# A change to a kernel

A Trainium2 kernel in raw Bass. Each change is traced through the code before it is run; then its result is given, and at the end why.

## The inputs

From the reference program:

~~~python
kernel_name = 'mk_flamingo_gated_d1_seqx_r2_41d4cf'
~~~

The reference program's inputs, by name, type and shape:

~~~text
x: float32 [4, 2048, 512]
ctx_1024: float32 [4, 77, 512]
mask_1x1xSxS2_ik0: int32 [1, 1, 2048, 77]
g_xattn: float32 [1]
g_ffn: float32 [1]
L0_xattn_wq: float32 [512, 512]
L0_xattn_bq: float32 [512]
L0_xattn_wk: float32 [512, 512]
L0_xattn_bk: float32 [512]
L0_xattn_wv: float32 [512, 512]
L0_xattn_bv: float32 [512]
L0_xattn_wo: float32 [512, 512]
L0_xattn_bo: float32 [512]
L0_ffn_clip_x: float32 [1]
L0_ffn_clip_down: float32 [1]
L0_ffn_w_gate: float32 [1408, 512]
L0_ffn_w_up: float32 [1408, 512]
L0_ffn_w_down: float32 [512, 1408]
~~~

## The kernel

This version passes the check below. Parts that the changes do not touch are left out, as marked.

~~~python
from contextlib import ExitStack
import numpy as np
import concourse.bass as bass
from concourse import mybir
from concourse.alu_op_type import AluOpType as ALU
f32 = mybir.dt.float32
f32r = mybir.dt.float32r
bf16 = mybir.dt.bfloat16
fp16 = mybir.dt.float16
i8 = mybir.dt.int8
i32 = mybir.dt.int32
ACT = mybir.ActivationFunctionType
AX = mybir.AxisListType
B, S, D = 4, 2048, 512
KEYS = 77
H, DK = 16, 32
I = 1408
P = 128
TOK = 4 * P
CH = B * S // TOK
CB = S // TOK
DB = D // P
IB = I // P
HG = P // DK
G = H // HG
GK = HG * KEYS
# ... lines 27 to 33 stand in the diff
PAIRS = -(-IB // 2)
STEP = 256
STEPS = B * S // STEP
def wait(eng, sem, value):
    if not (isinstance(value, int) and value <= 0):
        eng.wait_ge(sem, value)
# ... lines 40 to 42 left out
def at_index(ap, axis, index):
    where = [slice(None)] * len(ap.shape)
    where[axis] = index if isinstance(index, int) else bass.ds(index, 1)
    got = ap[tuple(where)]
    return got if isinstance(index, int) else got.squeeze(axis)
def build(nc, x, ctx, mask, g_xattn, g_ffn, wq, bq, wk, bk, wv, bv, wo, bo, clip_x, clip_down,
          w_gate, w_up, w_down, out):
    stack = ExitStack()
    with stack:
        def sem(name):
            return stack.enter_context(nc.semaphore(name))
# ... lines 54 to 56 left out
        def place(at, *tensors):
            made = []
            for name, shape, dt in tensors:
                made.append(nc.alloc_sbuf_tensor_at(name, shape, dt, offset=at))
# ... lines 61 to 67 stand in the diff
            ("gates", [P, 4], f32),
            ("wsc", [P, 2, IB], f32),
            ("sd", [P, DB], f32),
            ("stat2", [P, 3, CH * 4], f32),
            ("rstd2", [P, CH * 4], f32),
# ... lines 73 to 79 stand in the diff
        att_at = w_at + 2 * 2 * DB * I
        (raw, wi8, Kbd, WqT_hi, WqT_lo, WoT_hi, WoT_lo, Vb, at) = place(
            att_at,
            ("raw", [P, I], f32), ("wi8", [P, I], i8),
# ... lines 84 to 93 stand in the diff
        qT_at = at
        qT_hi, qT_lo, at = place(at, ("qT_hi", [P, DB, TOK], f32r), ("qT_lo", [P, DB, TOK], f32r))
# ... lines 96 to 106 stand in the diff
            ("mx", [P, 2, 8], f32), ("rs", [P, 2, H], f32), ("ri", [P, 2, H], f32),
            ("r2", [P, 2, H], f32), ("units", [P, H], f32))
        assert at <= USABLE, at
        Kimg, kimg_end = place(w_at, ("Kimg", [P, B, 2, G, GK], f32r))
# ... lines 111 to 122 stand in the diff
        hs, hs_end = place(w_end + 4 * IB * STEP, ("hs", [P, 2, IB, STEP], f32))
        xqT, _ = place(hs_end, ("xqT", [P, 2, DB, TOK], bf16))
        x2, _ = place(x2_at, ("x2", [P, CH * 4, D], f32))
        raw_d, wi8_d, wbf_d, _ = place(x2_at + (CH - 2) * 4 * 4 * D, ("raw_d", [P, I], f32), ("wi8_d", [P, I], i8),
                                       ("wbf_d", [P, I], bf16))
        hl, hi8, _ = place(w_end, ("hl", [P, 3, IB, STEP], f32), ("hi8", [P, 2, IB, STEP], i8))
        hq, y, sdrow, ones, _ = place(w_at, ("hq", [P, 2, IB, STEP], bf16), ("y", [P, 2, 2, D], f32),
                                      ("sdrow", [P, D], f32), ("ones", [P, P], f32))
        sdiag, _ = place(w_at + 2 * 2 * IB * STEP, ("sdiag", [P, D], f32))
# ... lines 132 to 138 stand in the diff
        x_out = out.rearrange("b s d -> (b s) d").rearrange("(c p j) d -> c p j d", p=P, j=4)
# ... lines 140 to 156 stand in the diff
        raw_in, w_step, w_bytes, w_int, w_in = map(sem, ("raw_in", "w_step", "w_bytes", "w_int", "w_in"))
        b1_step, b1_pow, b1_red, xq_scaled = map(sem, ("b1_step", "b1_pow", "b1_red", "xq_scaled"))
        x2_in, xq_step, xq_made, xqt_go, xqt_in = map(
            sem, ("x2_in", "xq_step", "xq_made", "xqt_go", "xqt_in"))
        gu_mm, sil_made, h_made, h_max = map(sem, ("gu_mm", "sil_made", "h_made", "h_max"))
# ... lines 162 to 168 left out
        def slot(c, n):
            return c % n
        def tiles_of(t, n):
            return slice(t, t + n) if isinstance(t, int) else bass.ds(t, n)
        def heads(ap):
            return ap.rearrange("p g (h k) -> p g h k", k=KEYS)
        def by_head(ap, pitch=KP):
            return ap.rearrange("p (h k) -> p h k", k=pitch)[:, :, :KEYS]
        def by_tile(ap):
            return ap.rearrange("p (j t) -> p j t", t=P)
        def image_of(b):
            return (b + B - 1) % B
        LN1 = 7
        WS = 4
        GROUPS = [(0, 4), (4, 8), (8, IB)]
# ... lines 184 to 194 stand in the diff
                    sp.dma_start(raw[:, k * D:(k + 1) * D], rows).then_inc(raw_in, 16)
            def load_down(d):
                rows = at_index(w_down.rearrange("(d p) i -> d p i", p=P), 0, d)
# ... lines 198 to 210 left out
            sp.dma_start(bv_sb[:], bv.partition_broadcast(KEYS)).then_inc(small_in, 16)
            sp.dma_start(bo_sb[:], bo.partition_broadcast(P)).then_inc(small_in, 16)
            for n, one in enumerate((g_xattn, g_ffn, clip_x, clip_down)):
                sp.dma_start(gates[:, n:n + 1], one.partition_broadcast(P)).then_inc(small_in, 16)
            sp.dma_start(swo[:], by_block(wo)).then_inc(wo_in, 16)
# ... lines 216 to 267 stand in the diff
                        wait(sp, gu_mm, IB * (c - 1))
# ... lines 269 to 272 left out
            def store_h(c, then=lambda: None):
                for n, (a, b) in enumerate(GROUPS):
                    sp.wait_ge(h_made, IB * c + b)
                    for s in range(2):
                        sp.dma_start(at_index(h_dram, 0, 2 * c + s)[:, a:b, :],
# ... lines 278 to 284 stand in the diff
            load_x2(1)
            def transpose_down(d):
                sp.wait_ge(w_int, IB + d + 1)
                sp.dma_start_transpose(Wd_T[:, :, d * P:(d + 1) * P], wbf_d[:]).then_inc(w_in, 16)
# ... lines 289 to 338 left out
        def _(pool):
# ... lines 340 to 345 left out
            nc.gpsimd.memset(Kimg[:].rearrange("p b a g k -> p (b a g k)").bitcast(i32), 0).then_inc(zero_made, 1)
            for n, value in enumerate((-0.5, 1.5, EPS)):
# ... lines 348 to 364 stand in the diff
                wait(pool, xn_made, 4 * c)
                nc.gpsimd.tensor_tensor(y1[:], ve1[:], fixed[:, 0, :], ALU.pow).then_inc(ln1_step, 1)
                pool.wait_ge(ln1_step, n + 1)
                nc.gpsimd.tensor_tensor(t1[:], y1[:], y1[:], ALU.mult).then_inc(ln1_step, 1)
# ... lines 369 to 373 left out
                nc.gpsimd.tensor_tensor(t1[:], t1[:], fixed[:, 1, :], ALU.add).then_inc(ln1_step, 1)
                pool.wait_ge(ln1_step, n + 5)
                nc.gpsimd.tensor_tensor(r1[:], t1[:], y1[:], ALU.mult).then_inc(ln1_step, 1)
                pool.wait_ge(ln1_step, n + 6)
# ... lines 378 to 384 stand in the diff
                nc.gpsimd.tensor_tensor(fd[:], e[:, :, :FOLD], e[:, :, FOLD:], ALU.add).then_inc(folded, 1)
            def normalise(c, j):
                pool.wait_ge(ri_made, 4 * c + j + 1)
                nc.gpsimd.tensor_tensor(r2[:, j % 2, :], ri[:, j % 2, :], units[:], ALU.mult).then_inc(ri_scaled, 1)
                pool.wait_ge(ri_scaled, 4 * c + j + 1)
                pr = by_head(Pr[:, j, :])
                nc.gpsimd.tensor_tensor(pr, pr, r2[:, j % 2, :].unsqueeze(2).to_broadcast([P, H, KEYS]),
# ... lines 392 to 403 stand in the diff
                fold(c, 0)
                normalise(c, 0)
                scale1(c + 1)
                for j in range(1, 4):
                    fold(c, j)
                    p_low(c, j - 1)
# ... lines 410 to 417 stand in the diff
            for j in range(1, 4):
# ... lines 419 to 437 left out
        def _(pe):
# ... lines 439 to 471 left out
            for b in range(B):
                psum = take()[:KEYS, :]
                for kb in range(DB):
                    last = nc.tensor.matmul(psum, ctxT[:, kb, b * KEYS:(b + 1) * KEYS], WvT[:, kb, :],
                                            start=(kb == 0), stop=(kb == DB - 1))
                last.then_inc(set_mm, 1)
            pe.wait_ge(wo_in, 16)
            transposed(swo, P, DB)
            def transpose_x(c, a, b):
# ... lines 481 to 491 stand in the diff
                    last.then_inc(xt_mm, 1)
            def queries(c):
                for m in range(DB):
                    for kb in range(DB):
# ... lines 496 to 498 left out
                        last = three(work[:, m, :], WqT_hi[:, kb, ms], WqT_lo[:, kb, ms],
                                     xnT_hi[:, kb, :], xnT_lo[:, kb, :], kb == 0, kb == DB - 1)
                    last.then_inc(q_mm, 1)
            def scores(c, half):
                j, hh = half // 2, half % 2
# ... lines 504 to 537 stand in the diff
                        pe.wait_ge(o_lo, 4 * c + kb + 1)
                    last = three(work[:, j, :], oT_hi[:, j, kb, :], oT_lo[:, j, kb, :],
                                 WoT_hi[:, kb, :], WoT_lo[:, kb, :], kb == 0, kb == DB - 1)
                last.then_inc(y_mm, 1)
            def turn(c):
# ... lines 543 to 555 stand in the diff
                scores(c, 7)
                project(c - 1, 2)
                transpose_x(c + 1, 0, 2)
                project(c - 1, 3)
                transpose_x(c + 1, 2, DB)
                queries(c + 1)
            def last_turn(c):
                scores(c, 0)
                scores(c, 1)
                values(c - 1, 0)
# ... lines 566 to 573 stand in the diff
                scores(c, 6)
                project(c - 1, 1)
                scores(c, 7)
# ... lines 577 to 580 left out
            for half in range(6):
                scores(0, half)
            transpose_x(1, 0, DB)
# ... lines 584 to 595 stand in the diff
                n = 2 * (it % 3)
                return [work[:, n, :], work[:, n + 1, :]] if n < 4 else [score[:, 0, :], score[:, 1, :]]
            def gate_up(c, half, it):
# ... lines 599 to 601 left out
                for k, psum in enumerate(pair_of(it)):
                    for kb in range(DB):
                        last = nc.tensor.matmul(psum, W_T[:, k, kb, it * P:(it + 1) * P], xqT[:, half, kb, :],
# ... lines 605 to 637 left out
        def _(act):
            nc_a = nc.scalar
            act.wait_ge(small_in, 128)
# ... lines 641 to 658 stand in the diff
                    nc_a.activation(xn[:, j, :], x_of(c)[:, j, :], ACT.Copy,
                                    accum_out=ls1[:, 0, j:j + 1]).then_inc(ln1_sum, 1)
            def ln1_means(c):
# ... lines 662 to 668 stand in the diff
                                    accum_out=ls1[:, 1, j:j + 1]).then_inc(ln1_sq, 1)
            def ln1_variance(c):
                act.wait_ge(ln1_sq, 4 * c + 4)
# ... lines 672 to 679 stand in the diff
            for kb in range(DB):
                act.wait_ge(set_mm, 13 + kb)
                nc_a.activation(WqT_hi[:, kb, :], work[:, kb, :], ACT.Copy).then_inc(set_hi, 1)
# ... lines 683 to 709 left out
            def exps(c, j):
                act.wait_ge(s_sub, 8 * c + 2 * j + 2)
                nc_a.activation(by_head(Pr[:, j, :]), by_head(Pr[:, j, :]), ACT.Exp,
# ... lines 713 to 726 stand in the diff
                    wait(act, ln2_max, c)
                    act.wait_ge(ln2_mean, c + 1)
                for j in range(a, b):
                    t = tiles_of(4 * c + j, 1)
                    nc_a.activation(dv[:, j, :], x_of(c)[:, j, :], ACT.Square, bias=stat2[:, 0, t],
                                    scale=-1.0, accum_out=stat2[:, 1, t]).then_inc(ln2_dev, 1)
            def weight_units(block_no, parts, scale_to):
                act.wait_ge(w_step, WS * block_no + 1)
# ... lines 735 to 741 stand in the diff
                cut = count // 2
                for k in range(2):
                    part = slice(k * cut, (k + 1) * cut)
                    s = k if parts == 2 else 0
                    nc_a.activation(to[:, part], src[:, part], ACT.Copy, scale=wam[:, 2, s:s + 1]).then_inc(w_bytes, 1)
            def weight_cast(block_no, count, src, to):
# ... lines 748 to 793 stand in the diff
                o_high(c - 1, 0)
# ... lines 795 to 801 left out
                exps(c, 2)
# ... lines 803 to 809 stand in the diff
            for m in range(DB):
# ... lines 811 to 816 left out
            p_high(0, 0)
# ... lines 818 to 832 stand in the diff
            p_high(0, 3)
# ... lines 834 to 855 stand in the diff
                nc_a.activation(dv[:, j, :], x_of(c)[:, j, :], ACT.Square, bias=stat2[:, 0, t],
                                scale=-1.0, accum_out=stat2[:, 1, t]).then_inc(ln2_dev, 1)
            act.wait_ge(b1_step, 2)
            nc_a.activation(rstd2[:], newt[:, 0, :], ACT.Sqrt).then_inc(b1_pow, 1)
# ... lines 860 to 898 left out
        def _(dve):
# ... lines 900 to 922 left out
            for m in range(DB):
                dve.wait_ge(set_hi, 5 + m)
                for j in range(HG):
                    rows = slice(j * DK, (j + 1) * DK)
                    cols = slice(j * KEYS, (j + 1) * KEYS)
                    last = v.scalar_tensor_tensor(
                        Kimg[rows, :, 1, m, cols],
                        work[rows, m, :B * KEYS].rearrange("p (b k) -> p b k", k=KEYS),
                        bk_sb[rows, m:m + 1], Kimg[rows, :, 0, m, cols].bitcast(f32), ALU.add, ALU.subtract)
                last.then_inc(set_ev, 1)
# ... lines 933 to 944 stand in the diff
            clear_pads(4)
# ... lines 946 to 954 left out
            def softmax(c, half):
                n, j, hh = half % 2, half // 2, half % 2
                src = heads(score[:, 2 * n:2 * n + 2, :GK])
                m8 = mx[:, n, :].rearrange("p (g h) -> p g h", g=2)
                dve.wait_ge(s_mm, 8 * c + half + 1)
                wait(dve, s_sub, 8 * c + half - 1)
                v.tensor_reduce(m8, src, AX.X, ALU.max).then_inc(s_max, 1)
                dve.wait_ge(s_max, 8 * c + half + 1)
                wait(dve, p_lo, 4 * c + j - 3)
                dst = Pr[:, j, hh * 2 * HG * KP:(hh + 1) * 2 * HG * KP].rearrange(
                    "p (g h k) -> p g h k", g=2, k=KP)[:, :, :, :KEYS]
                v.tensor_tensor(dst, src, m8.unsqueeze(3).to_broadcast([P, 2, HG, KEYS]),
                                ALU.subtract).then_inc(s_sub, 1)
# ... lines 968 to 980 left out
            def o_low(c, g):
                dve.wait_ge(o_hi, 4 * c + g + 1)
                v.tensor_tensor(oT_lo[:, :, g, :], by_tile(work[:, g, :]), oT_hi[:, :, g, :].bitcast(f32),
                                ALU.subtract).then_inc(o_lo, 1)
# ... lines 985 to 996 stand in the diff
                dve.wait_ge(raw_in, 32 * block_no + 32)
                wait(dve, w_bytes, 2 * block_no)
                whole = src[:, :parts * per_part].rearrange("p (a k) -> p a k", a=parts)
                v.tensor_reduce(wam[:, 0, :parts], whole, AX.X, ALU.max, apply_absolute_value=True).then_inc(w_step, 1)
# ... lines 1001 to 1007 stand in the diff
                o_low(c - 1, 1)
                softmax(c, 2)
                o_low(c - 1, 2)
# ... lines 1011 to 1018 stand in the diff
                softmax(c, 6)
                softmax(c, 7)
                residual(c - 1, 2)
                sums(c, 2)
                x_low(c + 1, 0, 2)
# ... lines 1024 to 1033 stand in the diff
                q_low(c + 1, 2)
                q_low(c + 1, 3)
            def last_turn(c):
# ... lines 1037 to 1044 stand in the diff
                o_low(c - 1, 3)
                softmax(c, 4)
# ... lines 1047 to 1075 left out
            weight_peaks(0, 2, D, raw)
# ... lines 1077 to 1086 stand in the diff
            for g in range(G):
                o_low(c, g)
            def last_maximum(j):
                dve.wait_ge(ln2_dev, 4 * c + j + 1)
# ... lines 1091 to 1218 left out
def kernel(**inputs):
# ... lines 1220 to 1223 left out
    for name in _INS:
        a = np.ascontiguousarray(inputs[name])
        arrays[f"in_{name}"] = a
        args.append(nc.dram_tensor(f"in_{name}", a.shape, mybir.dt.from_np(a.dtype), kind="ExternalInput").ap())
    args.append(nc.dram_tensor("out_x", (B, S, D), f32, kind="ExternalOutput").ap())
# ... lines 1229 to 1231 left out
~~~

## The check

Each version is built for the chip and then run in the instruction-level simulator with its race detector on. The run must end, and the outputs must be finite and agree with the reference within bounds. A version can fail by a data race, a semaphore race, a deadlock, NaN or inf, wrong values, a read of memory that it has not written, or a refusal by the build. The simulator fills memory that was never written with NaN and refuses most reads of bytes that still belong to an earlier tile. The race detector takes semaphore waits and drains, with what follows from them, as order. Queue order serves between TensorE's matmuls and transposes, except in the row-tile case below; on another engine it does not order a compute instruction's write after an earlier compute instruction's read, whatever the distance. It also counts as data races, when nothing orders them, two engines on one PSUM bank and 32-partition quadrant, reads included; two matmuls from different row tiles of one tiling mode into one bank and quadrant; and two Pool instructions in which different Q7 cores both read or both write the same 16 partitions, the cores being counted from each operand's start partition. A wait on an engine's compute instruction covers its earlier compute instructions. Most reads of SBUF or PSUM bytes last written under another tensor's name are refused, padding included.

## Change 1, to the kernel above

~~~diff
--- before.py
+++ after.py
@@ -27,7 +27,12 @@
 KP = 78
 HKP = H * KP
 FOLD = KP // 2
+PB = -(-H * KEYS // P)
+PARTS = [(h, r) for h in range(H) for r in range(h * KEYS // P, ((h + 1) * KEYS - 1) // P + 1)]
+NP = len(PARTS)
 P_UNIT = float(2 ** 15)
+V_TOP = float(2 ** 14)
+V_TINY = float(2.0 ** -90)
 EPS = 1e-5
 QMAX = 127.0
 MASKED = -float(2 ** 60)
@@ -61,7 +66,7 @@
                 at += -(-int(np.prod(shape[1:])) * size[dt] // 32) * 32
             return [*made, at]
         (ident, identb, bq_sb, gates, wsc, sd, stat2, rstd2, gm, gmr, scl, hmax,
-         newt, ve2, wam, fixed, small_end) = place(
+         newt, ve2, wam, fixed, vm, vmb, small_end) = place(
             base,
             ("ident", [P, P], f32), ("identb", [P, P], bf16),
             ("bq_sb", [P, DB], f32),
@@ -73,7 +78,7 @@
             ("gm", [P, 2], f32), ("gmr", [P, 2], f32), ("scl", [P, 8], f32),
             ("hmax", [P, CH, PAIRS], f32),
             ("newt", [P, 2, CH * 4], f32), ("ve2", [P, CH * 4], f32),
-            ("wam", [P, 3, 2], f32), ("fixed", [P, 3, 4], f32))
+            ("wam", [P, 3, 2], f32), ("fixed", [P, 3, 4], f32), ("vm", [P, 4], f32), ("vmb", [P, KEYS], f32))
         w_at = small_end
         W_T, Wd_T, w_end = place(w_at, ("W_T", [P, 2, DB, I], bf16), ("Wd_T", [P, IB, D], bf16))
         x2_at = (USABLE - CH * 4 * D * 4) // 64 * 64
@@ -84,10 +89,10 @@
             ("Kbd", [P, 2, G, GK], f32r),
             ("WqT_hi", [P, DB, D], f32r), ("WqT_lo", [P, DB, D], f32r),
             ("WoT_hi", [P, DB, D], f32r), ("WoT_lo", [P, DB, D], f32r),
-            ("Vb", [KEYS, 3, D], bf16))
+            ("Vb", [P, 2, NP * DK], fp16))
         wbf, _ = place(att_at, ("wbf", [P, I], bf16))
         PT_at = at
-        PT_hi, PT_lo, at = place(at, ("PT_hi", [P, H, TOK], fp16), ("PT_lo", [P, H, TOK], fp16))
+        PT_hi, PT_lo, at = place(at, ("PT_hi", [P, PB, TOK], fp16), ("PT_lo", [P, PB, TOK], fp16))
         xnT_at = at
         xnT_hi, xnT_lo, at = place(at, ("xnT_hi", [P, DB, TOK], f32r), ("xnT_lo", [P, DB, TOK], f32r))
         oT_hi, oT_lo, _ = place(xnT_at, ("oT_hi", [P, 4, DB, P], f32r), ("oT_lo", [P, 4, DB, P], f32r))
@@ -96,11 +101,11 @@
         Pr_at = at
         Pr, at = place(at, ("Pr", [P, 4, HKP], f32))
         dv, _ = place(Pr_at, ("dv", [P, 4, D], f32))
-        Ph, Pl, fd, at = place(at, ("Ph", [P, H * P], fp16), ("Pl", [P, H * P], fp16),
+        Ph, Pl, fd, at = place(at, ("Ph", [P, 2, PB * P], fp16), ("Pl", [P, 2, PB * P], fp16),
                                ("fd", [P, H, FOLD], f32))
         xn_at = at
         (xn, xs, maskb, bo_sb, ls1, ve1, y1, t1, r1, ls2, mx, rs, ri, r2, units, at) = place(
-            at, ("xn", [P, 4, D], f32), ("xs", [P, 3, 4, D], f32), ("maskb", [P, S // P, KEYS], bf16),
+            at, ("xn", [P, 4, D], f32), ("xs", [P, 4, 4, D], f32), ("maskb", [P, S // P, KEYS], bf16),
             ("bo_sb", [P, D], f32),
             ("ls1", [P, 4, 4], f32), ("ve1", [P, 4], f32), ("y1", [P, 4], f32),
             ("t1", [P, 4], f32), ("r1", [P, 4], f32), ("ls2", [P, 4], f32),
@@ -111,12 +116,13 @@
         assert kimg_end == att_at + 4 * I + I + 4 * 2 * G * GK
         swk, swv, swq, _ = place(PT_at, ("swk", [P, DB, D], f32), ("swv", [P, DB, D], f32),
                                  ("swq", [P, DB, D], f32))
-        v_three, v_rest, _ = place(PT_at, ("v_three", [KEYS, B, 3, D], bf16), ("v_rest", [KEYS, B, D], f32))
+        Vimg, _ = place(PT_at, ("Vimg", [P, B, 2, NP * DK], fp16))
         swo, sctx, bk_sb, bv_sb, _ = place(Pr_at, ("swo", [P, DB, D], f32), ("sctx", [KEYS, B, D], f32),
                                            ("bk_sb", [P, DB], f32), ("bv_sb", [KEYS, D], f32))
         WkT, WvT, _ = place(qT_at, ("WkT", [P, DB, D], f32), ("WvT", [P, DB, D], f32))
-        ctxT, _ = place(xnT_at, ("ctxT", [P, DB, B * KEYS], f32))
-        v_sb, _ = place(xn_at + 4 * (1 + 2) * 4 * D, ("v_sb", [KEYS, B, D], f32))
+        ctxT, _ = place(xnT_at + 2 * 4 * D, ("ctxT", [P, DB, B * KEYS], f32))
+        v_sb, v_two, _ = place(xn_at + 4 * (1 + 2) * 4 * D, ("v_sb", [KEYS, B, D], f32),
+                               ("v_two", [KEYS, B, 2, D], fp16))
         mask_i, _ = place(xn_at, ("mask_i", [P, S // P, KEYS], i32))
         xq_i8, xq, sil, _ = place(w_end, ("xq_i8", [P, 4, D], i8), ("xq", [P, 4, D], bf16),
                                   ("sil", [P, 2, TOK], f32))
@@ -132,7 +138,8 @@
         work = stack.enter_context(nc.psum_tensor("work", [P, 4, 512], f32))
         score = stack.enter_context(nc.psum_tensor("score", [P, 4, 512], f32))
         kimg_dram = nc.dram_tensor("kimg_dram", [P, B, 2 * G * GK], f32, kind="Internal").ap()
-        v_dram = nc.dram_tensor("v_dram", [KEYS, B, 3, D], bf16, kind="Internal").ap()
+        v_dram = nc.dram_tensor("v_dram", [P, B, 2 * NP * DK], fp16, kind="Internal").ap()
+        vm_dram = nc.dram_tensor("vm_dram", [KEYS], f32, kind="Internal").ap()
         x2_dram = nc.dram_tensor("x2_dram", [CH, P, 4, D], f32, kind="Internal").ap()
         h_dram = nc.dram_tensor("h_dram", [STEPS, P, IB, STEP], f32, kind="Internal").ap()
         x_in = x.rearrange("b s d -> (b s) d").rearrange("(c p j) d -> c p j d", p=P, j=4)
@@ -140,17 +147,20 @@
         wk_in, wv_in, wq_in, wo_in, ctx_in = map(sem, ("wk_in", "wv_in", "wq_in", "wo_in", "ctx_in"))
         small_in, mask_in, const_made, zero_made = map(sem, ("small_in", "mask_in", "const_made", "zero_made"))
         set_mm, set_hi, set_ev, gates_made = map(sem, ("set_mm", "set_hi", "set_ev", "gates_made"))
-        kimg_out, v_out, v_split, maskb_made, pad_made = map(
-            sem, ("kimg_out", "v_out", "v_split", "maskb_made", "pad_made"))
-        x_loaded, k_loaded, v_loaded, x2_stored, x2_last = map(
-            sem, ("x_loaded", "k_loaded", "v_loaded", "x2_stored", "x2_last"))
+        kimg_out, v_out, v_split, v_step, vm_out, vm_in, v_placed, maskb_made, pad_made = map(
+            sem, ("kimg_out", "v_out", "v_split", "v_step", "vm_out", "vm_in", "v_placed", "maskb_made", "pad_made"))
+        vzero = sem("vzero")
+        k_loaded, v_loaded, x2_stored = map(sem, ("k_loaded", "v_loaded", "x2_stored"))
+        x_loaded = [sem(f"x_loaded{n}") for n in range(4)]
         ln1_sum, ln1_mean, ln1_sq, ln1_var, ln1_step, xn_made = map(
             sem, ("ln1_sum", "ln1_mean", "ln1_sq", "ln1_var", "ln1_step", "xn_made"))
         xt_mm, xt_hi, xt_lo = map(sem, ("xt_mm", "xt_hi", "xt_lo"))
         q_mm, q_hi, q_lo = map(sem, ("q_mm", "q_hi", "q_lo"))
         s_mm, s_max, s_sub, exp_made, folded, sum_made, ri_made, ri_scaled, p_made = map(
             sem, ("s_mm", "s_max", "s_sub", "exp_made", "folded", "sum_made", "ri_made", "ri_scaled", "p_made"))
-        p_hi, p_lo, pt_go, pt_hi_in, pt_lo_in = map(sem, ("p_hi", "p_lo", "pt_go", "pt_hi_in", "pt_lo_in"))
+        p_hi, p_lo, pt_go = map(sem, ("p_hi", "p_lo", "pt_go"))
+        pt_hi_in = [sem(f"pt_hi_in{n}") for n in range(2)]
+        pt_lo_in = [sem(f"pt_lo_in{n}") for n in range(2)]
         o_mm, o_hi, o_lo = map(sem, ("o_mm", "o_hi", "o_lo"))
         y_mm, x_biased, x2_made = map(sem, ("y_mm", "x_biased", "x2_made"))
         ln2_mean, ln2_dev, ln2_max = map(sem, ("ln2_mean", "ln2_dev", "ln2_max"))
@@ -184,11 +194,12 @@
         @block.sync
         def _(sp):
             def load_x(c):
-                sp.dma_start(at_index(xs, 1, slot(c, 3)), at_index(x_in, 0, c)).then_inc(x_loaded, 16)
-            def batch_of(c):
-                return c // CB
-            def load_v(c):
-                sp.dma_start(Vb[:], at_index(v_dram, 1, image_of(batch_of(c)))).then_inc(v_loaded, 16)
+                sp.dma_start(xs[:, c % 4], x_in[c]).then_inc(x_loaded[c % 4], 16)
+            def store_x2(c):
+                sp.wait_ge(x2_made, 4 * (c + 1))
+                sp.dma_start(x2_dram[c], xs[:, c % 4]).then_inc(x2_stored, 16)
+            def load_v(b):
+                sp.dma_start(Vb[:].rearrange("p n d -> p (n d)"), v_dram[:, image_of(b)]).then_inc(v_loaded, 16)
             def load_gate_up(i):
                 for k, w in enumerate((w_gate, w_up)):
                     rows = at_index(w.rearrange("(i p) d -> i p d", p=P), 0, i)
@@ -216,52 +227,69 @@
             load_x(0)
             sp.dma_start(mask_i[:].rearrange("p (c j) k -> p c (j k)", j=4),
                          mask.rearrange("a b (c p j) k -> p (a b c) (j k)", p=P, j=4)).then_inc(mask_in, 16)
-            sp.wait_ge(x_loaded, 16)
+            sp.wait_ge(x_loaded[0], 16)
             load_x(1)
             sp.wait_ge(set_hi, 8)
             sp.wait_ge(set_ev, 20)
             sp.dma_start(kimg_dram, Kimg[:].rearrange("p b a g k -> p b (a g k)").bitcast(f32)).then_inc(kimg_out, 16)
-            sp.wait_ge(v_split, 6)
-            sp.dma_start(v_dram, v_three[:]).then_inc(v_out, 16)
+            sp.wait_ge(v_step, 1)
+            sp.dma_start(vm_dram.rearrange("(k a) -> k a", a=1), vm[:KEYS, 0:1]).then_inc(vm_out, 16)
+            sp.wait_ge(vm_out, 16)
+            sp.dma_start(vmb[:], vm_dram.partition_broadcast(P)).then_inc(vm_in, 16)
+            sp.wait_ge(v_split, 3)
+            sp.wait_ge(vzero, 1)
+            for n, (h, r) in enumerate(PARTS):
+                a, b = max(h * KEYS, r * P), min((h + 1) * KEYS, (r + 1) * P)
+                sp.dma_start(Vimg[a - r * P:b - r * P, :, :, n * DK:(n + 1) * DK],
+                             v_two[a - h * KEYS:b - h * KEYS, :, :, h * DK:(h + 1) * DK]).then_inc(v_placed, 16)
             sp.wait_ge(kimg_out, 16)
             load_gate_up(0)
+            sp.wait_ge(v_placed, 16 * NP)
+            images = Vimg[:].rearrange("p b n d -> p b (n d)")
+            sp.dma_start(Vb[:].rearrange("p n d -> p (n d)"), images[:, image_of(0)]).then_inc(v_loaded, 16)
+            sp.dma_start(v_dram, images).then_inc(v_out, 16)
+            load_x(2)
+            load_x(3)
             sp.wait_ge(v_out, 16)
-            load_v(0)
             def transpose_p(c, j, part):
                 src, dst, made, landed = ((Ph, PT_hi, p_hi, pt_hi_in), (Pl, PT_lo, p_lo, pt_lo_in))[part]
                 sp.wait_ge(made, 4 * c + j + 1)
                 if j == 0 and part == 0:
                     wait(sp, o_mm, 4 * c)
                 sp.sem_inc(pt_go, 1)
-                sp.dma_start_transpose(dst[:, :, j * P:(j + 1) * P], src[:]).then_inc(landed, 16)
+                sp.dma_start_transpose(dst[:, :, j * P:(j + 1) * P], src[:, j % 2, :]).then_inc(landed[j % 2], 16)
             def transpose_gate_up(i):
                 sp.wait_ge(w_int, i + 1)
                 sp.sem_inc(pt_go, 1)
                 into = W_T[:, :, :, i * P:(i + 1) * P] if isinstance(i, int) else W_T[:, :, :, bass.ds(i * P, P)]
                 sp.dma_start_transpose(into.rearrange("p a b k -> p (a b) k"), wbf[:, :2 * D]).then_inc(w_in, 16)
-            def turn(c, next_raw=False, weights_in=False, first=False):
-                if not first:
-                    if next_raw:
-                        sp.wait_ge(w_in, 16 * c)
-                        load_gate_up(c)
+            def turn(c):
+                if c >= 2:
+                    store_x2(c - 2)
+                if 1 <= c < IB:
+                    sp.wait_ge(w_in, 16 * c)
+                    load_gate_up(c)
+                if 2 <= c < CH - 2:
+                    sp.wait_ge(ln2_dev, 4 * (c - 1))
+                    sp.wait_ge(x2_stored, 16 * (c - 1))
+                    load_x(c + 2)
+                if c and c % CB == 0:
                     sp.wait_ge(o_mm, 4 * c)
-                    load_v(c)
+                    load_v(c // CB)
                 for j in range(4):
                     transpose_p(c, j, 0)
                     transpose_p(c, j, 1)
-                if weights_in:
+                if c < IB:
                     transpose_gate_up(c)
-            turn(0, weights_in=True, first=True)
-            turn(1, True, True)
-            with sp.Fori(2, IB) as c:
-                turn(c, True, True)
-            with sp.Fori(IB, CH) as c:
+            for c in range(CH):
                 turn(c)
+            store_x2(CH - 2)
             def load_x2(c):
                 sp.dma_start(x2[:, tiles_of(4 * c, 4), :], at_index(x2_dram, 0, c)).then_inc(x2_in, 16)
             sp.wait_ge(x2_stored, 16 * (CH - 1))
             sp.wait_ge(o_mm, 4 * CH)
             load_x2(0)
+            store_x2(CH - 1)
             def transpose_xq(c, half):
                 for j in range(4):
                     if j == 0:
@@ -278,7 +306,7 @@
                                      hs[:, s, a:b, :]).then_inc(h_stored[n], 16)
                     if n == 0:
                         then()
-            sp.wait_ge(x2_last, 16)
+            sp.wait_ge(x2_stored, 16 * CH)
             sp.wait_ge(ln2_max, CH + 3)
             sp.wait_ge(x2_in, 16)
             transpose_xq(0, 0)
@@ -348,17 +376,7 @@
                 nc.gpsimd.memset(fixed[:, n, :], value).then_inc(pad_made, 1)
             nc.gpsimd.memset(units[:], P_UNIT).then_inc(pad_made, 1)
             for padded in (Ph, Pl):
-                nc.gpsimd.memset(padded[:].bitcast(bf16), 0.0).then_inc(pad_made, 1)
-            pool.wait_ge(set_ev, 24)
-            nc.gpsimd.tensor_scalar(v_sb[:], v_sb[:], 1.0 / P_UNIT, 0.0, ALU.mult, ALU.add).then_inc(v_split, 1)
-            rest = v_sb
-            for n in range(3):
-                pool.wait_ge(v_split, 2 * n + 1)
-                nc.gpsimd.tensor_copy(v_three[:, :, n, :], rest[:]).then_inc(v_split, 1)
-                if n < 2:
-                    pool.wait_ge(v_split, 2 * n + 2)
-                    nc.gpsimd.tensor_tensor(v_rest[:], rest[:], v_three[:, :, n, :], ALU.subtract).then_inc(v_split, 1)
-                    rest = v_rest
+                nc.gpsimd.memset(padded[:].rearrange("p n k -> p (n k)").bitcast(bf16), 0.0).then_inc(pad_made, 1)
             def scale1(c):
                 n = LN1 * c
                 pool.wait_ge(ln1_var, c + 1)
@@ -378,7 +396,15 @@
                 nc.gpsimd.tensor_tensor(ls1[:, 3, :], ls1[:, 2, :], r1[:], ALU.mult).then_inc(ln1_step, 1)
             pool.wait_ge(pad_made, 4)
             scale1(0)
-            pool.wait_ge(gates_made, 3)
+            pool.wait_ge(set_mm, 28)
+            nc.gpsimd.memset(Vimg[:].rearrange("p b n d -> p (b n d)").bitcast(bf16), 0.0).then_inc(vzero, 1)
+            pool.wait_ge(v_step, 5)
+            nc.gpsimd.tensor_scalar(v_sb[:], v_sb[:], vm[:KEYS, 2:3], 0.0, ALU.mult, ALU.add).then_inc(v_split, 1)
+            pool.wait_ge(v_split, 1)
+            nc.gpsimd.tensor_copy(v_two[:, :, 0, :], v_sb[:]).then_inc(v_split, 1)
+            pool.wait_ge(v_split, 2)
+            nc.gpsimd.tensor_tensor(v_two[:, :, 1, :], v_sb[:], v_two[:, :, 0, :], ALU.subtract).then_inc(v_split, 1)
+            pool.wait_ge(gates_made, 4)
             def fold(c, j):
                 pool.wait_ge(exp_made, 4 * c + j + 1)
                 e = Pr[:, j, :].rearrange("p (h k) -> p h k", k=KP)
@@ -392,12 +418,13 @@
                                         ALU.mult).then_inc(p_made, 1)
             def p_low(c, j):
                 pool.wait_ge(p_hi, 4 * c + j + 1)
-                wait(pool, pt_lo_in, 16 * (4 * c + j))
-                nc.gpsimd.tensor_tensor(by_head(Pl[:], P), by_head(Pr[:, j, :]), by_head(Ph[:], P),
-                                        ALU.subtract).then_inc(p_lo, 1)
+                wait(pool, pt_lo_in[j % 2], 16 * (2 * c + j // 2))
+                n = j % 2
+                nc.gpsimd.tensor_tensor(by_head(Pl[:, n, :H * KEYS], KEYS), by_head(Pr[:, j, :]),
+                                        by_head(Ph[:, n, :H * KEYS], KEYS), ALU.subtract).then_inc(p_lo, 1)
             def bias(c):
                 pool.wait_ge(xn_made, 4 * c + 4)
-                xc = at_index(xs, 1, slot(c, 3))
+                xc = xs[:, c % 4]
                 nc.gpsimd.tensor_tensor(xc, xc, bo_sb[:].unsqueeze(1).to_broadcast([P, 4, D]),
                                         ALU.add).then_inc(x_biased, 1)
             def turn(c):
@@ -410,8 +437,7 @@
                     normalise(c, j)
                 p_low(c, 3)
                 bias(c)
-            turn(0)
-            with pool.Fori(1, CH - 1) as c:
+            for c in range(CH - 1):
                 turn(c)
             c = CH - 1
             normalise(c, 0)
@@ -481,11 +507,12 @@
                 if a == 0:
                     pe.wait_ge(xn_made, 4 * c + 4)
                 for kb in range(a, b):
-                    if isinstance(c, int) and c == 0:
+                    if c == 0:
                         pe.wait_ge(set_ev, 25 + kb)
-                    if isinstance(c, int) and c == 1:
+                    elif c == 1:
                         pe.wait_ge(q_lo, 1 + kb)
-                    wait(pe, x2_made, 4 * c - 7 + kb)
+                    else:
+                        pe.wait_ge(x2_made, 4 * c - 7 + kb)
                     for j in range(4):
                         last = nc.tensor.transpose(work[:, kb, j * P:(j + 1) * P],
                                                    xn[:, j, kb * P:(kb + 1) * P], ident[:])
@@ -504,34 +531,48 @@
                 if half < 2:
                     pe.wait_ge(q_lo, 4 * c + 2 * half + 2)
                 if half == 0:
-                    pe.wait_ge(k_loaded, 16 * c) if not isinstance(c, int) or c > 0 else pe.wait_ge(set_ev, 20)
+                    pe.wait_ge(k_loaded, 16 * (c // CB)) if c >= CB else pe.wait_ge(set_ev, 20)
                 wait(pe, s_sub, 8 * c + half - 1)
-                keys = Kimg[:, image_of(0)] if isinstance(c, int) and c == 0 else Kbd
+                keys = Kimg[:, image_of(0)] if c < CB else Kbd
                 for b in range(2):
                     g = 2 * hh + b
                     psum = score[:, 2 * (half % 2) + b, :GK]
                     js = slice(j * P, (j + 1) * P)
                     three(psum, qT_hi[:, g, js], qT_lo[:, g, js], keys[:, 0, g, :], keys[:, 1, g, :], True, False)
-                    m = at_index(maskb, 1, 4 * slot(c, CB) + j)
+                    m = maskb[:, 4 * (c % CB) + j]
                     last = nc.tensor.matmul(psum.rearrange("p (h k) -> p h k", k=KEYS), identb[:],
                                             m.unsqueeze(1).to_broadcast([P, HG, KEYS]), start=False, stop=True)
                 last.then_inc(s_mm, 1)
-            PASSES = [(0, PT_hi), (1, PT_hi), (2, PT_hi), (0, PT_lo), (1, PT_lo)]
-            def values(c, g, after_queries=True):
-                if g == 0:
-                    pe.wait_ge(v_loaded, 16 * c + 16)
-                    pe.wait_ge(pt_hi_in, 64 * c + 64)
-                    pe.wait_ge(pt_lo_in, 64 * c + 64)
+            PASSES = [(0, PT_hi), (1, PT_hi), (0, PT_lo)]
+            def values(c, half, after_queries=True):
+                groups = (2 * half, 2 * half + 1)
+                if half == 0:
+                    pe.wait_ge(v_loaded, 16 * (c // CB) + 16)
+                    for n in range(2):
+                        pe.wait_ge(pt_hi_in[n], 32 * c + 32)
+                        pe.wait_ge(pt_lo_in[n], 32 * c + 32)
                 if after_queries:
-                    pe.wait_ge(q_lo, 4 * c + 5 + g)
+                    pe.wait_ge(q_lo, 4 * c + 6 + 2 * half)
                 else:
-                    pe.wait_ge(x2_made, 4 * c + g - 3)
-                for n, (piece, pt) in enumerate(PASSES):
+                    pe.wait_ge(x2_made, 4 * c + 2 * half - 2)
+                columns = []
+                for j in range(HG):
+                    column = []
+                    for g in groups:
+                        pairs = [(piece, pt, n, r) for piece, pt in PASSES
+                                 for n, (h, r) in enumerate(PARTS) if h == HG * g + j]
+                        column += [(g, pair, n == 0, n == len(pairs) - 1) for n, pair in enumerate(pairs)]
+                    columns.append(column)
+                left = {g: sum(one[0] == g for column in columns for one in column) for g in groups}
+                for turn_of in range(max(map(len, columns))):
                     for j in range(HG):
-                        h = HG * g + j
-                        last = nc.tensor.matmul(work[j * DK:(j + 1) * DK, g, :], Vb[:, piece, h * DK:(h + 1) * DK],
-                                                pt[:KEYS, h, :], start=(n == 0), stop=(n == len(PASSES) - 1))
-                last.then_inc(o_mm, 1)
+                        if turn_of < len(columns[j]):
+                            g, (piece, pt, n, r), first, last = columns[j][turn_of]
+                            made = nc.tensor.matmul(work[j * DK:(j + 1) * DK, g, :], Vb[:, piece, n * DK:(n + 1) * DK],
+                                                    pt[:, r, :], start=first, stop=last)
+                            left[g] -= 1
+                            if left[g] == 0:
+                                made.then_inc(o_mm, 1)
             def project(c, j):
                 for kb in range(DB):
                     if j == 0:
@@ -543,13 +584,11 @@
                 scores(c, 0)
                 scores(c, 1)
                 values(c - 1, 0)
+                scores(c, 2)
                 values(c - 1, 1)
-                scores(c, 2)
-                values(c - 1, 2)
-                values(c - 1, 3)
                 scores(c, 3)
+                scores(c, 4)
                 project(c - 1, 0)
-                scores(c, 4)
                 scores(c, 5)
                 project(c - 1, 1)
                 scores(c, 6)
@@ -566,8 +605,6 @@
                 scores(c, 2)
                 values(c - 1, 1)
                 scores(c, 3)
-                values(c - 1, 2)
-                values(c - 1, 3)
                 scores(c, 4)
                 project(c - 1, 0)
                 scores(c, 5)
@@ -584,12 +621,11 @@
             scores(0, 6)
             scores(0, 7)
             queries(1)
-            turn(1)
-            with pe.Fori(2, CH - 1) as c:
+            for c in range(1, CH - 1):
                 turn(c)
             last_turn(CH - 1)
-            for g in range(G):
-                values(CH - 1, g, after_queries=False)
+            for half in range(2):
+                values(CH - 1, half, after_queries=False)
             for j in range(4):
                 project(CH - 1, j)
             def pair_of(it):
@@ -641,18 +677,13 @@
             nc_a.activation(gates[:, 2:4], gates[:, 2:4], ACT.Sigmoid).then_inc(gates_made, 1)
             nc_a.activation(gates[:, 0:2], gates[:, 0:2], ACT.Tanh).then_inc(gates_made, 1)
             def x_of(c):
-                return at_index(xs, 1, slot(c, 3))
-            def load_x(c):
-                act.dma_start(at_index(xs, 1, slot(c, 3)), at_index(x_in, 0, c)).then_inc(x_loaded, 16)
-            def load_k(c):
+                return xs[:, c % 4]
+            def load_k(b):
                 act.dma_start(Kbd[:].rearrange("p a g k -> p (a g k)").bitcast(f32),
-                              at_index(kimg_dram, 1, image_of(c // CB))).then_inc(k_loaded, 16)
-            def store_x2(c, stored=x2_stored):
-                act.wait_ge(x2_made, 4 * (c + 1))
-                act.dma_start(at_index(x2_dram, 0, c), x_of(c)).then_inc(stored, 16)
+                              kimg_dram[:, image_of(b)]).then_inc(k_loaded, 16)
             def ln1_sums(c):
-                act.wait_ge(x_loaded, 16 * c + 16)
-                if isinstance(c, int) and c == 0:
+                act.wait_ge(x_loaded[c % 4], 16 * (c // 4) + 16)
+                if c == 0:
                     act.wait_ge(maskb_made, 1)
                 wait(act, xt_mm, 4 * c)
                 for j in range(4):
@@ -662,7 +693,7 @@
                 act.wait_ge(ln1_sum, 4 * c + 4)
                 nc_a.activation(ls1[:, 2, :], ls1[:, 0, :], ACT.Copy, scale=-1.0 / D).then_inc(ln1_mean, 1)
             def ln1_squares(c, a, b):
-                if a == 0 and isinstance(c, int):
+                if a == 0:
                     act.wait_ge(ln1_mean, c + 1)
                 for j in range(a, b):
                     nc_a.activation(xn[:, j, :], x_of(c)[:, j, :], ACT.Square, bias=ls1[:, 2, j:j + 1],
@@ -672,8 +703,7 @@
                 nc_a.activation(ve1[:], ls1[:, 1, :], ACT.Identity, bias=fixed[:, 2, 0:1],
                                 scale=1.0 / D).then_inc(ln1_var, 1)
             def norm1(c):
-                if isinstance(c, int):
-                    act.wait_ge(ln1_step, LN1 * c + LN1)
+                act.wait_ge(ln1_step, LN1 * c + LN1)
                 for j in range(4):
                     nc_a.activation(xn[:, j, :], x_of(c)[:, j, :], ACT.Identity, bias=ls1[:, 3, j:j + 1],
                                     scale=r1[:, j:j + 1]).then_inc(xn_made, 1)
@@ -713,14 +743,15 @@
                                 scale=DK ** -0.5).then_inc(exp_made, 1)
             def p_high(c, j):
                 act.wait_ge(p_made, 4 * c + j + 1)
-                wait(act, pt_hi_in, 16 * (4 * c + j))
-                nc_a.activation(by_head(Ph[:], P), by_head(Pr[:, j, :]), ACT.Copy).then_inc(p_hi, 1)
+                wait(act, pt_hi_in[j % 2], 16 * (2 * c + j // 2))
+                wait(act, p_lo, 4 * c + j - 1)
+                nc_a.activation(by_head(Ph[:, j % 2, :H * KEYS], KEYS), by_head(Pr[:, j, :]), ACT.Copy).then_inc(p_hi, 1)
             def o_high(c, g):
                 act.wait_ge(o_mm, 4 * c + g + 1)
                 nc_a.activation(oT_hi[:, :, g, :], by_tile(work[:, g, :]), ACT.Copy).then_inc(o_hi, 1)
             def mean2(c):
-                t = tiles_of(4 * c, 4)
-                nc_a.activation(stat2[:, 0, t], ls2[:], ACT.Copy, scale=1.0 / D).then_inc(ln2_mean, 1)
+                act.wait_ge(x2_made, 4 * c + 4)
+                nc_a.activation(stat2[:, 0, 4 * c:4 * c + 4], ls2[:], ACT.Copy, scale=1.0 / D).then_inc(ln2_mean, 1)
             def deviations(c, a, b):
                 if a == 0:
                     act.wait_ge(p_lo, 4 * c + 6)
@@ -735,7 +766,7 @@
                 nc_a.activation(wam[:, 1, :parts], wam[:, 0, :parts], ACT.Copy, scale=1.0 / QMAX).then_inc(w_step, 1)
                 nc_a.activation(scale_to, wam[:, 0, :parts], ACT.Copy, scale=1.0 / QMAX).then_inc(w_step, 1)
             def gate_up_units(i):
-                weight_units(i, 2, wsc[:, :, i] if isinstance(i, int) else wsc[:, :, bass.ds(i, 1)].squeeze(2))
+                weight_units(i, 2, wsc[:, :, i])
             def weight_bytes(block_no, parts, count, src, to):
                 act.wait_ge(w_step, WS * block_no + 4)
                 wait(act, w_int, block_no)
@@ -748,46 +779,40 @@
                 act.wait_ge(w_bytes, 2 * block_no + 2)
                 wait(act, w_in, 16 * block_no)
                 nc_a.activation(to[:, :count], src[:, :count], ACT.Copy).then_inc(w_int, 1)
-            def turn(c, weights=False, next_load=True):
+            def turn(c):
                 ln1_sums(c + 1)
                 o_high(c - 1, 0)
                 ln1_means(c + 1)
                 o_high(c - 1, 1)
-                act.wait_ge(ln1_mean, c + 2)
                 exps(c, 0)
                 ln1_squares(c + 1, 0, 1)
                 o_high(c - 1, 2)
-                ln1_squares(c + 1, 1, 2)
                 o_high(c - 1, 3)
-                ln1_squares(c + 1, 2, 4)
+                ln1_squares(c + 1, 1, 4)
                 ln1_variance(c + 1)
                 exps(c, 1)
-                act.wait_ge(ln1_step, LN1 * (c + 1) + LN1)
                 p_high(c, 0)
                 norm1(c + 1)
                 exps(c, 2)
                 p_high(c, 1)
                 exps(c, 3)
-                load_k(c + 1)
+                if c % CB == CB - 1:
+                    act.wait_ge(s_mm, 8 * c + 8)
+                    load_k(c // CB + 1)
                 x_high(c + 1, 0, DB)
-                store_x2(c - 1)
                 mean2(c - 1)
                 p_high(c, 2)
                 deviations(c - 1, 0, 2)
                 q_high(c + 1, 0)
                 deviations(c - 1, 2, 4)
-                if next_load:
-                    act.wait_ge(ln2_dev, 4 * c)
-                    act.wait_ge(x2_stored, 16 * c)
-                    load_x(c + 2)
-                if weights:
+                if c < IB:
                     gate_up_units(c)
                 q_high(c + 1, 1)
                 p_high(c, 3)
-                if weights:
+                if c < IB:
                     weight_bytes(c, 2, 2 * D, raw, wi8)
                 q_high(c + 1, 2)
-                if weights:
+                if c < IB:
                     weight_cast(c, 2 * D, wi8, wbf)
                 q_high(c + 1, 3)
             def last_turn(c):
@@ -803,7 +828,6 @@
                 p_high(c, 2)
                 exps(c, 3)
                 p_high(c, 3)
-                store_x2(c - 1)
                 mean2(c - 1)
                 deviations(c - 1, 0, 4)
             x_high(0, 0, DB)
@@ -818,15 +842,11 @@
             exps(0, 1)
             norm1(1)
             p_high(0, 1)
-            act.wait_ge(v_split, 6)
-            load_x(2)
             exps(0, 2)
             x_high(1, 0, DB)
             p_high(0, 2)
             q_high(1, 0)
             exps(0, 3)
-            act.wait_ge(kimg_out, 16)
-            load_k(1)
             q_high(1, 1)
             gate_up_units(0)
             weight_bytes(0, 2, 2 * D, raw, wi8)
@@ -834,22 +854,15 @@
             q_high(1, 2)
             weight_cast(0, 2 * D, wi8, wbf)
             q_high(1, 3)
-            turn(1, True)
-            with act.Fori(2, IB) as c:
-                turn(c, True)
-            with act.Fori(IB, CH - 2) as c:
+            for c in range(1, CH - 1):
                 turn(c)
-            turn(CH - 2, next_load=False)
             c = CH - 1
             last_turn(c)
             for g in range(G):
                 o_high(c, g)
             act.wait_ge(ln2_max, c)
             for j in range(4):
-                if j == 3:
-                    store_x2(c, x2_last)
-                else:
-                    act.wait_ge(x2_made, 4 * c + j + 1)
+                act.wait_ge(x2_made, 4 * c + j + 1)
                 t = slice(4 * c + j, 4 * c + j + 1)
                 nc_a.activation(stat2[:, 0, t], ls2[:, j:j + 1], ACT.Copy, scale=1.0 / D).then_inc(ln2_mean, 1)
                 act.wait_ge(ln2_mean, c + j + 1)
@@ -933,12 +946,26 @@
             for b in range(B):
                 dve.wait_ge(set_mm, 21 + b)
                 v.tensor_tensor(v_sb[:, b, :], work[:KEYS, b, :], bv_sb[:], ALU.add).then_inc(set_ev, 1)
+            dve.wait_ge(set_ev, 24)
+            v.tensor_reduce(vm[:KEYS, 0:1], v_sb[:].rearrange("k b d -> k (b d)"), AX.X, ALU.max,
+                            apply_absolute_value=True).then_inc(v_step, 1)
             for kb in range(DB):
                 dve.wait_ge(set_hi, 9 + kb)
                 v.tensor_tensor(WoT_lo[:, kb, :], work[:, kb, :], WoT_hi[:, kb, :].bitcast(f32),
                                 ALU.subtract).then_inc(set_ev, 1)
             dve.wait_ge(gates_made, 2)
             v.tensor_scalar(bo_sb[:], bo_sb[:], gates[:, 0:1], None, ALU.mult).then_inc(gates_made, 1)
+            dve.wait_ge(vm_in, 16)
+            v.tensor_reduce(vm[:, 1:2], vmb[:], AX.X, ALU.max).then_inc(v_step, 1)
+            dve.wait_ge(v_step, 2)
+            v.tensor_scalar(vm[:, 1:2].bitcast(i32), vm[:, 1:2].bitcast(i32), 0x7F800000, None,
+                            ALU.bitwise_and).then_inc(v_step, 1)
+            dve.wait_ge(v_step, 3)
+            v.tensor_scalar(vm[:, 3:4], vm[:, 1:2], V_TINY, 1.0 / V_TOP, ALU.max, ALU.mult).then_inc(v_step, 1)
+            dve.wait_ge(v_step, 4)
+            v.reciprocal(vm[:, 2:3], vm[:, 3:4]).then_inc(v_step, 1)
+            v.tensor_scalar(gates[:, 0:1], gates[:, 0:1], vm[:, 3:4], 1.0 / P_UNIT,
+                            ALU.mult, ALU.mult).then_inc(gates_made, 1)
             def clear_pads(tiles):
                 pads = Pr[:, :tiles, :].rearrange("p j (h k) -> p (j h) k", k=KP)[:, :, KEYS:]
                 v.memset(pads, 0.0).then_inc(pad_made, 1)
@@ -985,12 +1012,12 @@
             def residual(c, j):
                 dve.wait_ge(y_mm, 4 * c + j + 1)
                 dve.wait_ge(x_biased, c + 1)
-                xt = at_index(xs, 1, slot(c + 3, 3))[:, j, :]
+                xt = xs[:, c % 4, j, :]
                 v.scalar_tensor_tensor(xt, work[:, j, :], gates[:, 0:1], xt, ALU.mult, ALU.add,
                                        accum_out=ls2[:, j:j + 1]).then_inc(x2_made, 1)
             def ln2_maxima(c):
                 dve.wait_ge(ln2_dev, 4 * c + 4)
-                v.tensor_reduce(stat2[:, 2, tiles_of(4 * c, 4)], dv[:], AX.X, ALU.max).then_inc(ln2_max, 1)
+                v.tensor_reduce(stat2[:, 2, 4 * c:4 * c + 4], dv[:], AX.X, ALU.max).then_inc(ln2_max, 1)
                 dve.wait_ge(ln2_max, c + 1)
                 clear_pads(2)
             def weight_peaks(block_no, parts, per_part, src):
@@ -1001,7 +1028,7 @@
             def weight_rates(block_no, parts):
                 dve.wait_ge(w_step, WS * block_no + 3)
                 v.reciprocal(wam[:, 2, :parts], wam[:, 1, :parts]).then_inc(w_step, 1)
-            def turn(c, weights=False):
+            def turn(c):
                 softmax(c, 0)
                 softmax(c, 1)
                 o_low(c - 1, 0)
@@ -1011,8 +1038,8 @@
                 o_low(c - 1, 3)
                 sums(c, 0)
                 softmax(c, 3)
+                softmax(c, 4)
                 residual(c - 1, 0)
-                softmax(c, 4)
                 softmax(c, 5)
                 sums(c, 1)
                 residual(c - 1, 1)
@@ -1024,10 +1051,10 @@
                 residual(c - 1, 3)
                 x_low(c + 1, 2, DB)
                 sums(c, 3)
-                if weights:
+                if c < IB:
                     weight_peaks(c, 2, D, raw)
                 q_low(c + 1, 0)
-                if weights:
+                if c < IB:
                     weight_rates(c, 2)
                 q_low(c + 1, 1)
                 ln2_maxima(c - 1)
@@ -1037,8 +1064,8 @@
                 softmax(c, 0)
                 softmax(c, 1)
                 o_low(c - 1, 0)
+                o_low(c - 1, 1)
                 softmax(c, 2)
-                o_low(c - 1, 1)
                 whole_sums(c, 0)
                 softmax(c, 3)
                 o_low(c - 1, 2)
@@ -1077,10 +1104,7 @@
             weight_rates(0, 2)
             q_low(1, 2)
             q_low(1, 3)
-            turn(1, True)
-            with dve.Fori(2, IB) as c:
-                turn(c, True)
-            with dve.Fori(IB, CH - 1) as c:
+            for c in range(1, CH - 1):
                 turn(c)
             c = CH - 1
             last_turn(c)
~~~

### Trace

1. Hunks in order.
- Constants: PB, PARTS, NP, V_TOP, V_TINY.
- Small tensors `vm`, `vmb`.
- `Vb` becomes `[P, 2, NP*DK]` fp16; PT gets PB blocks.
- `Ph`/`Pl` get two slots; `xs` gets four.
- `Vimg` lies on PT_at, `ctxT` moves 4096 bytes up, `v_two` joins `v_sb`.
- `v_dram` reshaped, `vm_dram` added.
- Semaphores: `v_step`, `vm_out`, `vm_in`, `v_placed`, `vzero`; `x_loaded` in 4, `pt_hi_in`/`pt_lo_in` in 2; `x2_last` gone.
- SP: loads, x2 stores, V placement, unrolled turns.
- Pool: V scaling and split, `gates_made` 4, packed `p_low`.
- PE: `scores` on Kimg while c < CB, `values` by halves, reorder.
- ACT: `load_k` per batch, stores and loads removed, new waits.
- DVE: V maximum and scale, residual slot, reorder.

2. Numbers. H*KEYS = 1232, so PB = 10. Nine 128-row boundaries each cut a head, so NP = 25. CH = 16, CB = 4. Space: Vb +128, PT -12288, Ph/Pl +2048, xs +8192, vm/vmb +352. The total falls.

3. Overlays. swk, swv and swq need 24576 bytes against a PT of 20480, so swq reaches 4096 bytes into xnT; ctxT starts at `xnT_at + 2 * 4 * D` = +4096. They touch but do not overlap. Later xnT writes follow `xt_mm`, which covers the earlier PE reads. `v_sb` is xs slot 2 and `v_two` slot 3, each 8192 bytes. `load_x(2)` and `load_x(3)` follow `sp.wait_ge(v_placed, 16 * NP)`, after `v_two` is read out and, through `v_split` 3, after `v_sb` is done with.

4. V scale. DVE makes `vm[:KEYS, 0:1]` after `set_ev` 24, v_step 1. SP waits for it, stores, waits `vm_out`, broadcasts; DVE waits `vm_in`. Then v_step 2, 3, 4, 5 each wait for their predecessor. Could the `gates` write overtake the `bo_sb` instruction that reads gates? The v_step 4 wait is on a later DVE instruction and covers it. Residual's scaled gate is ordered through Pool's `gates_made` 4 and `x_biased`. The bitwise and acts on raw bits, as the Trainium skill's DVE scalar-operand page describes. V after scaling is below 2^15, P at most 2^15: both fit fp16. The final factor vm3/P_UNIT undoes both scales.

5. Pool split. The `Vimg` memset waits `set_mm` 28, covering the PE transposes of swk/swv. `v_split` 1 and 2 order the three Pool steps, and SP waits `v_split` 3 and `vzero` 1 before the 25 placements. Their regions are disjoint; `v_placed` 400 needs all of them.

6. Vb and PT. SP then issues two DMAs: `sp.dma_start(Vb..., images[:, image_of(0)]).then_inc(v_loaded, 16)` and `sp.dma_start(v_dram, images).then_inc(v_out, 16)`. It waits only `v_out` 16. Image 3 occupies PT_at + 9600 to 12800. PT_hi ends at 10240, PT_lo follows. `transpose_p(0, 0, 1)` writes `PT_lo[:, :, 0:128]`, first at PT_at + 10240 to 10496, inside image 3. What orders that write after the Vb copy's read? SP has no `v_loaded` wait. The transpose waits `p_lo` 1, from Pool after `p_hi`, `p_made`, `exp_made`, `s_sub`, `s_mm`; none of these chains shows a `v_loaded` wait. The only printed one is in `values`, whose first run is in PE turn 1, after these transposes must land.

7. Does `v_out` cover the earlier copy? They are two separate DMAs. The Trainium skill's DMA page says completion is not FIFO per issuing engine and that the completion semaphore is the ordering an author has. It does say that, within one queue of one SDMA engine, a later completed descriptor implies earlier reads finished, so silicon may well be safe here when both use 16 engines. The detector described takes semaphore waits and drains, and "covers its earlier ones" is said of engine instructions. The change itself gives in-flight DMAs on SP's queue separate semaphores. By those terms the read of image 3 and the PT write are unordered.

8. Transposed P slots. `p_high(c, j)` waits `pt_hi_in[j % 2]` at 16*(2c + j//2): c=0, j=2 gives 16, the landing of j=0; c=1, j=0 gives 32. It also waits `p_lo` 4c+j-1, Pool's read two tiles back. `p_low` does the same with pt_lo_in. Pads 1232 to 1280 are memset in both slots. `values` needs 32c+32 per parity: all four tiles.

9. `values`. Each column j runs group g even, then odd, in different banks, with `start` on each group's first pass. The even group ends within 6 turns; a column with a split even head is at least 9 long, so the odd group ends later and `o_mm` counts in order. The wait `q_lo` 4c+6+2*half covers both banks. Rows outside a head meet zeros in Vb.

10. K image. Image 3 sits at w_at + 29568 to 39424, exactly Kbd; raw and wi8 end at 29568. c = 0..3 read the bytes as Kimg, their last writer's name. `load_k` at c = 3, 7, 11 waits `s_mm` 8c+8; `k_loaded` 16*(c//CB) matches. The removed `kimg_out` wait is replaced by SP's wait through `raw_in` and `w_step` to ACT.

11. x slots. SP turn c stores c-2, waits `ln2_dev` 4(c-1) and `x2_stored` 16(c-1), then loads c+2 into that slot: c=2 gives 4, 16 and slot 0; c=13 gives slot 3. `x_loaded[c % 4]` at 16*(c//4)+16 is one load per count. `mean2` regains the removed `x2_made` wait. The end waits `x2_stored` 240, then 256, which need every store. `load_x2(0)` lands in PT after `o_mm` 64.

12. Reorder. PE scores 3 and 4 need only softmax 1 and 2; DVE softmax 3 and 4 precede residual 0, matching project 0 after scores 4. No cycle shows.

13. Weighing. Every other place closes on a printed wait. The Vb copy out of Vimg is the only access without one: its bytes are overwritten by the first PT_lo transpose, and only a wait on a different DMA lies between. The forecast is a data race, with the remaining doubt on whether the detector lets `v_out` stand for the earlier DMA on the same queue.

Verdict before the run: it fails with a data race (chance of passing: 40 in 100).

### Result

The version passed the check. It also gave the right result on a Trainium2 chip.

## Why change 1 passed

A near version failed with a semaphore race:

~~~text
SemaphoreRace: Activation (I-7478) waits for semaphore $151 pt_hi_in >= 16, which can be met by SP (I-205) (incremented it to 16) and also by SP (I-211) (incremented it to 32): on hardware the wait may pass after either.
~~~

From that version to this one (the hunks that bear on the fault; 5 others are left out):

~~~diff
--- before.py
+++ after.py
@@ -159,5 +159,7 @@
         s_mm, s_max, s_sub, exp_made, folded, sum_made, ri_made, ri_scaled, p_made = map(
             sem, ("s_mm", "s_max", "s_sub", "exp_made", "folded", "sum_made", "ri_made", "ri_scaled", "p_made"))
-        p_hi, p_lo, pt_go, pt_hi_in, pt_lo_in = map(sem, ("p_hi", "p_lo", "pt_go", "pt_hi_in", "pt_lo_in"))
+        p_hi, p_lo, pt_go = map(sem, ("p_hi", "p_lo", "pt_go"))
+        pt_hi_in = [sem(f"pt_hi_in{n}") for n in range(2)]
+        pt_lo_in = [sem(f"pt_lo_in{n}") for n in range(2)]
         o_mm, o_hi, o_lo = map(sem, ("o_mm", "o_hi", "o_lo"))
         y_mm, x_biased, x2_made = map(sem, ("y_mm", "x_biased", "x2_made"))
@@ -256,5 +258,5 @@
                     wait(sp, o_mm, 4 * c)
                 sp.sem_inc(pt_go, 1)
-                sp.dma_start_transpose(dst[:, :, j * P:(j + 1) * P], src[:, j % 2, :]).then_inc(landed, 16)
+                sp.dma_start_transpose(dst[:, :, j * P:(j + 1) * P], src[:, j % 2, :]).then_inc(landed[j % 2], 16)
             def transpose_gate_up(i):
                 sp.wait_ge(w_int, i + 1)
@@ -417,5 +419,5 @@
             def p_low(c, j):
                 pool.wait_ge(p_hi, 4 * c + j + 1)
-                wait(pool, pt_lo_in, 16 * (4 * c + j - 1))
+                wait(pool, pt_lo_in[j % 2], 16 * (2 * c + j // 2))
                 n = j % 2
                 nc.gpsimd.tensor_tensor(by_head(Pl[:, n, :H * KEYS], KEYS), by_head(Pr[:, j, :]),
@@ -547,6 +549,7 @@
                 if half == 0:
                     pe.wait_ge(v_loaded, 16 * (c // CB) + 16)
-                    pe.wait_ge(pt_hi_in, 64 * c + 64)
-                    pe.wait_ge(pt_lo_in, 64 * c + 64)
+                    for n in range(2):
+                        pe.wait_ge(pt_hi_in[n], 32 * c + 32)
+                        pe.wait_ge(pt_lo_in[n], 32 * c + 32)
                 if after_queries:
                     pe.wait_ge(q_lo, 4 * c + 6 + 2 * half)
@@ -741,5 +744,5 @@
             def p_high(c, j):
                 act.wait_ge(p_made, 4 * c + j + 1)
-                wait(act, pt_hi_in, 16 * (4 * c + j - 1))
+                wait(act, pt_hi_in[j % 2], 16 * (2 * c + j // 2))
                 wait(act, p_lo, 4 * c + j - 1)
                 nc_a.activation(by_head(Ph[:, j % 2, :H * KEYS], KEYS), by_head(Pr[:, j, :]), ACT.Copy).then_inc(p_hi, 1)
~~~

The riskiest place is the two-slot `Ph`. In the near version both transposes raised one `pt_hi_in`, and `p_high` waited for `16 * (4 * c + j - 1)`, which is 16 at c=0, j=2. `p_high(0, 1)` needed no landing (count 0), so the j=1 transpose could be issued with j=0 still in flight. The message names this: the Activation wait can be met by SP I-205 (to 16) or I-211 (to 32), the first two increments, so the j=0 and j=1 transposes.

The rule is in the message, and the Trainium skill's DMA page gives the chip's side: two DMAs in flight on one semaphore mix their partial counts, so 16 need not mean the first has landed. Slot 0 could then be refilled while still being read.

Now `then_inc(landed[j % 2], 16)` and `wait(act, pt_hi_in[j % 2], 16 * (2 * c + j // 2))` pair slot with semaphore. The next transpose of a parity waits for `p_hi`, raised only after `p_high` has seen the previous landing: (0,2) needs 16 from (0,0) alone, (1,0) needs 32. `p_low` does the same with `pt_lo_in`; `values` waits 32c+32 on each parity.

The trace in hindsight. Step 7 went wrong, and the verdict of step 13 with it. Step 6 holds, and the overlap is real: image 3 spans PT_at + 9600 to 12800, and the first `PT_lo` transpose writes from 10240. Step 7 then set aside the page's own sentence: within one queue of one SDMA engine, when a later descriptor completes, an earlier one has finished reading. Only a read of `Vimg` had to be protected. Both copies go out on SP in order, and each has 128 partitions outermost on both sides, so by the page's rule both use k = 16, the same engines. `sp.wait_ge(v_out, 16)` therefore covers the reads of the first copy. The pass fits that, though no message shows how the detector accepted it. "Completion is not FIFO" is said there of a later DMA that runs on fewer engines.

Step 8 counted the parity waits correctly but never asked whether two transposes could be in flight on one semaphore, the fault the near version had.

To carry over. When a staging buffer gains a second slot, check for each intermediate wait on a completion semaphore that every increment it does not count is ordered after the wait or after the increments it counts. For a source buffer reused after a later DMA's wait, check same queue and same engines, and whether only the earlier read needs covering.
